# A change to a kernel

A Trainium2 kernel in raw Bass. Each change is traced through the code before it is run; then its result is given, and at the end why.

## The inputs

From the reference program:

~~~python
kernel_name = 'mk_pixart_seq_d4_seqx_r4_9c30e6'
~~~

The reference program's inputs, by name, type and shape:

~~~text
x: float32 [8, 256, 256]
cond_1024: float32 [8, 256]
ctx_768: float32 [8, 77, 192]
L0_xcond_ln1_w: float32 [256]
L0_xcond_ln1_b: float32 [256]
L0_xcond_g1_w: float32 [256, 256]
L0_xcond_g1_b: float32 [256]
L0_xcond_b1_w: float32 [256, 256]
L0_xcond_b1_b: float32 [256]
L0_xcond_ln2_w: float32 [256]
L0_xcond_ln2_b: float32 [256]
L0_xcond_g2_w: float32 [256, 256]
L0_xcond_g2_b: float32 [256]
L0_xcond_b2_w: float32 [256, 256]
L0_xcond_b2_b: float32 [256]
L0_xcond_sa_wq: float32 [256, 1024]
L0_xcond_sa_wkv: float32 [256, 2048]
L0_xcond_sa_wo: float32 [1024, 256]
L0_xcond_sa_bo: float32 [256]
L0_xcond_ca_lnc_w: float32 [192]
L0_xcond_ca_lnc_b: float32 [192]
L0_xcond_ca_wq: float32 [256, 1024]
L0_xcond_ca_wkv: float32 [192, 2048]
L0_xcond_ca_wo: float32 [1024, 256]
L0_xcond_ca_bo: float32 [256]
L0_xcond_ff_w1: float32 [256, 1024]
L0_xcond_ff_b1: float32 [1024]
L0_xcond_ff_w2: float32 [1024, 256]
L0_xcond_ff_b2: float32 [256]
L1_xcond_n1_w: float32 [256, 512]
L1_xcond_n1_b: float32 [512]
L1_xcond_n2_w: float32 [256, 512]
L1_xcond_n2_b: float32 [512]
L1_xcond_n3_w: float32 [256, 512]
L1_xcond_n3_b: float32 [512]
L1_xcond_q1: float32 [256, 1024]
L1_xcond_k1: float32 [256, 1024]
L1_xcond_v1: float32 [256, 1024]
L1_xcond_o1_w: float32 [1024, 256]
L1_xcond_o1_b: float32 [256]
L1_xcond_q2: float32 [256, 1024]
L1_xcond_k2: float32 [192, 1024]
L1_xcond_v2: float32 [192, 1024]
L1_xcond_o2_w: float32 [1024, 256]
L1_xcond_o2_b: float32 [256]
L1_xcond_ff_w1: float32 [256, 2048]
L1_xcond_ff_b1: float32 [2048]
L1_xcond_ff_w2: float32 [1024, 256]
L1_xcond_ff_b2: float32 [256]
L2_xcond_W_ada: float32 [256, 1536]
L2_xcond_b_ada: float32 [1536]
L2_xcond_W_qkv: float32 [256, 768]
L2_xcond_b_qkv: float32 [768]
L2_xcond_W_proj: float32 [256, 256]
L2_xcond_b_proj: float32 [256]
L2_xcond_W_ctx: float32 [192, 256]
L2_xcond_b_ctx: float32 [256]
L2_xcond_W_q: float32 [256, 256]
L2_xcond_W_k: float32 [256, 256]
L2_xcond_W_v: float32 [256, 256]
L2_xcond_W_out: float32 [256, 256]
L2_xcond_b_out: float32 [256]
L2_xcond_W_fc1: float32 [256, 1024]
L2_xcond_b_fc1: float32 [1024]
L2_xcond_W_fc2: float32 [1024, 256]
L2_xcond_b_fc2: float32 [256]
L3_xcond_ln1_w: float32 [256]
L3_xcond_ln1_b: float32 [256]
L3_xcond_ln2_w: float32 [256]
L3_xcond_ln2_b: float32 [256]
L3_xcond_ln3_w: float32 [256]
L3_xcond_ln3_b: float32 [256]
L3_xcond_Wqkv: float32 [256, 768]
L3_xcond_bqkv: float32 [768]
L3_xcond_Wos: float32 [256, 256]
L3_xcond_bos: float32 [256]
L3_xcond_Wq: float32 [256, 256]
L3_xcond_bq: float32 [256]
L3_xcond_Wk: float32 [192, 256]
L3_xcond_bk: float32 [256]
L3_xcond_Wv: float32 [192, 256]
L3_xcond_bv: float32 [256]
L3_xcond_Woc: float32 [256, 256]
L3_xcond_boc: float32 [256]
L3_xcond_W1: float32 [256, 1024]
L3_xcond_b1: float32 [1024]
L3_xcond_W2: float32 [1024, 256]
L3_xcond_b2: float32 [256]
L3_xcond_Wmod: float32 [256, 1536]
L3_xcond_bmod: float32 [1536]
~~~

## The kernel

This version passes the check below. Parts that the changes do not touch are left out, as marked.

~~~python
from contextlib import ExitStack
import concourse.bass as bass
from concourse import mybir
F32 = mybir.dt.float32
F16 = mybir.dt.float16
ALU = mybir.AluOpType
ACT = mybir.ActivationFunctionType
AXX = mybir.AxisListType.X
P = 128
B = 8
N = 256
D = 256
DT = D // P
TT = N // P
H = 16
M = 77
DC = 192
CP = DC // 2
FF = 4 * D
FT = FF // P
START = -1
RING = 2
HI, LO = 0, 1
class Stage:
    pass
def plan_stages():
    stages = []
    products = 2 * 4 + B
    units = tiles = rotated = pairs = key_heads = activations = splits = chunks = 0
    for layer in range(4):
        dh = 64 if layer < 2 else 16
        for kind in ("self", "cross", "ff"):
            st = Stage()
            st.index, st.layer, st.kind = len(stages), layer, kind
            st.dh, st.nt = dh, H * dh // P
            st.hpt = H // st.nt
            st.rope = layer == 0 and kind != "ff"
            st.product0, st.unit0, st.tile0, st.rotated0 = products, units, tiles, rotated
            st.norm0 = (B + 1) * st.index
            if kind == "ff":
                if layer == 1:
                    order = [(w, f) for f in range(FT) for w in ("gate", "up")]
                else:
                    order = [("gelu", f) for f in range(FT)]
                st.units = 0
            else:
                order = [("ctx", t) for t in range(2)] if (layer, kind) == (2, "cross") else []
                if st.rope:
                    items = [("raw", i) for i in range(2 * st.nt)]
                    order += items[:2]
                    for i in range(2 * st.nt):
                        order += [("rot", i)] + items[i + 2:i + 3]
                elif kind == "cross" and st.nt == 8:
                    order += [("q", 0), ("k", 0), ("q", 1), ("q", 2), ("k", 1), ("q", 3)]
                else:
                    order += [(w, t) for t in range(st.nt // 2) for w in ("q", "k")]
                st.key_tiles = 4 if kind == "cross" and st.nt == 8 else 2
# ... lines 58 to 64 stand in the diff
                if st.rope:
                    rotated += B * st.nt
            turned = [("h", d) for d in range(DT)]
            if kind == "ff":
                at = len(order) * 3 // 4
                order = order[:at] + turned[:1] + order[at:at + 1] + turned[1:] + order[at + 1:]
            else:
                order += turned
            if kind == "ff":
                st.head = []
                order += [("out", t) for t in range(TT)]
            assert len(st.head) % 2 == 0
            assert len(order) % 2 == 0
            st.order = order
            st.place = {p: i for i, p in enumerate(order)}
            st.paired = [p for p in order if p[0] in ("ctx", "q", "k", "v")]
            st.pair0, st.key0, st.act0 = pairs, key_heads, activations
            pairs += B * len(st.paired)
            if kind == "ff":
                activations += B * FT
            else:
                key_heads += B * H
            products += DT + B * len(order)
            if kind != "ff":
                products += len(st.head) + TT
            st.columns = {"self": 3 * DT * st.nt * P + st.nt * D, "cross": 3 * DT * st.nt * P + st.nt * D,
                          "ff": (2 if layer == 1 else 1) * DT * FF + FT * D}[kind]
            if (layer, kind) == (2, "cross"):
                st.columns += 2 * D
            stages.append(st)
    for st in stages:
        ahead = {"self": [2], "cross": [2], "ff": [2]}[st.kind]
        if st.index == 0:
            ahead = [1, 2]
        st.jobs = [stages[st.index + a] for a in ahead if st.index + a < len(stages)]
        st.split0, st.chunk0 = splits, chunks
        splits += B if st.jobs else 0
        chunks += B * len(st.jobs)
    return stages
def high(st, b, what):
    return b * len(st.paired) + (st.pair0 + st.paired.index(what) + 1)
def made(st, b, what):
    if b is START:
        return st.product0 + what[1] + 1
    if what[0] == "out" and st.kind != "ff":
        return b * len(st.order) + (st.product0 + DT + len(st.order) + st.place[what] + 1)
    return b * len(st.order) + (st.product0 + DT + st.place[what] + 1)
def used(st, b, what):
    if b is START:
        return (st.product0 + what[1]) // 2
    if what[0] == "out" and st.kind != "ff":
        return b * (len(st.order) // 2) + (st.product0 + DT + len(st.order) + st.place[what]) // 2
    return b * (len(st.order) // 2) + (st.product0 + DT + st.place[what]) // 2
def wait_stream(engine, product_taken, st, b):
    for tok in range(TT):
        engine.wait_ge(product_taken[bank_of(st, ("out", tok))], used(st, b, ("out", tok)) + 1)
def bank_of(st, what):
    return st.place[what] % 2
def build(nc, A, out):
    STAGES = plan_stages()
    with ExitStack() as ctx:
        def sb(name, shape):
            return ctx.enter_context(nc.sbuf_tensor(name, shape, F32))
        def psum(name, shape):
            return ctx.enter_context(nc.psum_tensor(name, shape, F32))
        def sem(name):
            return ctx.enter_context(nc.semaphore(name))
        x = sb("x", [P, B + 1, TT, D])
        weights_at = {"self": sb("self_w", [P, 8192]), "cross": sb("cross_w", [P, 8192]), "ff": sb("ff_w", [P, 6144])}
        staging = sb("staging", [P, 1536])
# ... lines 135 to 139 left out
        keys_r, values_r = sb("keys", [P, H * N]), sb("values", [P, TT * H * P])
        tall_r = sb("tall", [P, 8 * N])
        keys = keys_r[:].bitcast(F16).rearrange("p (h part n) -> p h part n", h=H, part=2)
        values = pair(values_r, TT, H, P)
# ... lines 144 to 151 left out
        xn = sb("xn", [P, TT, D])
# ... lines 153 to 181 left out
        bn = sb("bn", [P, TT, 6])
# ... lines 183 to 185 left out
        mv = sb("mv", [P, TT, 2])
        var_eps = sb("var_eps", [P, TT])
        rstd = sb("rstd", [P, TT])
        minus_half = sb("minus_half", [P, 8])
        epsilons = sb("epsilons", [P, 2, TT])
# ... lines 191 to 212 left out
        product_made = sem("product_made")
        product_taken = [sem("product_taken0"), sem("product_taken1")]
# ... lines 215 to 254 left out
        def mask(st, j):
            c = V["mask2" if st.hpt == 2 else "mask8"] + j
            return vec[:, c:c + 1]
        def bias_of(st, what):
            name = f"{st.kind}_{what}b{st.layer}"
            return name if name in V else None
        def split_weights(st):
            w = weights_at[st.kind][:].bitcast(F16)
            half = weights_at[st.kind].shape[1]
            return [w[:, 0:half], w[:, half:2 * half]]
        def weights(st):
            n, found = st.nt * P, []
            for w in split_weights(st):
                cuts = [w[:, i * DT * n:(i + 1) * DT * n].rearrange("p (k n) -> p k n", k=DT) for i in range(3)]
                at = 3 * DT * n
                o = w[:, at:at + st.nt * D].rearrange("p (t n) -> p t n", t=st.nt)
                c = w[0:CP, at + st.nt * D:at + st.nt * D + 2 * D].rearrange("p (k n) -> p k n", k=2) \
                    if (st.layer, st.kind) == (2, "cross") else None
                found.append((*cuts, o, c))
            return found
        def ff_weights(st):
            f = FF * (2 if st.layer == 1 else 1)
            return [(w[:, 0:DT * f].rearrange("p (k n) -> p k n", k=DT),
                     w[:, DT * f:DT * f + FT * D].rearrange("p (t n) -> p t n", t=FT)) for w in split_weights(st)]
        def value_slots(st, part, kt, half, rows_n):
            v = values[0:rows_n, part, kt]
            if st.value_cuts == 1 or st.hpt == 2:
                dims = [[st.hpt * P, H // st.value_cuts // st.hpt], [P + st.dh, st.hpt], [1, st.dh]]
            else:
                dims = [[P + st.dh, 8], [1, st.dh]]
            return bass.AP(tensor=v.tensor, offset=v.offset + half * 8 * P, ap=[list(v.ap[0])] + dims)
        def value_source(st, ap):
            if st.value_cuts == 1 or st.hpt == 2:
                return ap.rearrange("p (t j e) -> p t j e", j=st.hpt, e=st.dh)
            return ap.rearrange("p (j e) -> p j e", e=st.dh)
        def row_width(st):
            return N if st.kind == "self" else M
        def n_rows(st):
            return TT if st.kind == "self" else 2 * TT
        def summed_when(st, b, i):
            return b * (2 * st.nt) + (2 * st.rotated0 + RING + i + 1)
        def keys_when(st, b, h):
# ... lines 297 to 310 stand in the diff
            return (u if st.kind == "self" else 2 * u) // st.hpt
        def ends_tile(st, u):
            return u == st.units - 1 or unit_tile(st, u + 1) != unit_tile(st, u)
        def starts_tile(st, u):
            return u == 0 or unit_tile(st, u - 1) != unit_tile(st, u)
        def next_steps(st):
            if st.kind == "self":
                return (4, 5), 6, (7, 8), (9, 10), 11
            return (0, 0), 1, (2, 3), (4, 5), 6
        def head_part(st, step):
            many = 4 if st.rope else 1
            at = (step - st.units) * many
            return st.head[at:] if step == st.units + 4 else st.head[at:at + many]
        def late_tiles(st):
            if st.nt == 2:
                return []
            return list(range(st.nt - 2 if st.rope else st.nt - st.key_tiles, st.nt))
        block = ctx.enter_context(nc.Block())
        @block.sync
        def _(sp):
            for name, dst in (("ident", ident), ("vectors", vec)):
                sp.dma_start(dst[:], A[name]).then_inc(consts_in, 16)
            sp.dma_start(cond[:, 0], A["cond_t"]).then_inc(consts_in, 16)
            sp.dma_start(mod_w[0], A["mod_w0"].rearrange("(k p) n -> p k n", p=P)).then_inc(mod_w_in[0], 16)
            sp.dma_start(ctx_tok, A["ctx"]).then_inc(ctx_in, 16)
            for i in range(4):
                sp.dma_start(first_w[i], A["w0"][:, 2048 * i:2048 * (i + 1)]).then_inc(first_w_in[i], 16)
            sp.dma_start(x[:, 0:B], A["x"].rearrange("b (t p) d -> p b t d", p=P)).then_inc(x_in, 16)
            for name, dst in (("rot_m", rot_m[:]), ("cos_t", cos_t[:]), ("sin_t", sin_t[:])):
                sp.dma_start(dst, A[name]).then_inc(consts_in, 16)
            for layer in range(1, 4):
                sp.dma_start(mod_w[layer], A[f"mod_w{layer}"].rearrange("(k p) n -> p k n", p=P)).then_inc(mod_w_in[layer], 16)
            for st in STAGES:
                layer = st.layer
                if st.kind == "self":
                    if layer >= 2:
                        sp.wait_ge(bias_added, STAGES[3 * layer - 3].norm0)
                    sp.dma_start(rows[:, layer % 2, :], A[f"rows{layer}"][0].partition_broadcast(P)).then_inc(rows_in[layer % 2], 16)
                if (layer, st.kind) == (0, "ff"):
                    wait_stream(sp, product_taken, STAGES[1], B - 1)
                    sp.dma_start(ctx_all[:, 0:B], A["ctx_t"]).then_inc(ctx_in, 16)
                if st.jobs:
# ... lines 353 to 361 left out
            with sp.Fori(0, B) as b:
                wait_stream(sp, product_taken, last, b)
# ... lines 364 to 366 left out
        def _(pe):
            def turn_hidden(st, b, width_tiles):
                pe.wait_ge(xn_made, b + (st.norm0 + 2))
                for d in width_tiles:
                    bank = bank_of(st, ("h", d)) if b is not START else d % 2
                    pe.wait_ge(product_taken[bank], used(st, b, ("h", d)))
                    for t in range(TT):
                        last = nc.tensor.transpose(prod[bank][:, t * P:(t + 1) * P],
                                                   xn[:, t, d * P:(d + 1) * P], ident[:])
                    last.then_inc(product_made, 1)
            def wait_taken(st, b, what):
                if b is START:
                    pe.wait_ge(product_taken[what[1] % 2], used(st, b, what) + 1)
                else:
                    pe.wait_ge(product_taken[bank_of(st, what)], used(st, b, what) + 1)
# ... lines 382 to 385 left out
            def modulation(layer, at):
# ... lines 387 to 391 left out
                for half in range(2):
                    if at:
                        pe.wait_ge(product_taken[half], at // 2)
                    for j in range(nm):
                        g = half * nm + j
                        for k in range(DT):
                            last = nc.tensor.matmul(prod[half][:, j * B:(j + 1) * B],
                                                    mod_w[layer][:, k, g * P:(g + 1) * P], c[:, k],
                                                    start=(k == 0), stop=(k == DT - 1))
                    last.then_inc(product_made, 1)
            def projections(st, b, whats):
# ... lines 403 to 407 left out
                for what in whats:
                    name, i = what
                    bank = bank_of(st, what)
# ... lines 411 to 416 left out
                    pe.wait_ge(product_taken[bank], used(st, b, what))
                    if name == "rot":
                        n = N if i < st.nt else width
                        nc.tensor.matmul(g[:, 0:n], rot_m[:], raw[:, i % 2, 0:n],
                                         start=True, stop=True).then_inc(product_made, 1)
                        continue
                    is_q = name == "q" or (name == "raw" and i < st.nt)
                    if name == "v":
# ... lines 425 to 432 left out
                        last.then_inc(product_made, 1)
# ... lines 434 to 440 left out
                    for j, t in enumerate(tiles):
                        cols = slice(t * P, (t + 1) * P)
                        for k in range(2):
                            if name == "ctx":
                                left, right = [wc[p][:, k, cols] for p in range(2)], [ctx_b[:, p, k] for p in range(2)]
                            elif is_q:
# ... lines 447 to 451 left out
                    last.then_inc(product_made, 1)
            def unit_scores(st, b, u):
# ... lines 454 to 462 left out
                for qt in range(TT):
# ... lines 464 to 470 left out
            def unit_turn(st, b, u):
# ... lines 472 to 474 left out
                for i in range(2):
                    for qt in range(TT):
                        dst = slice(i * N + qt * P, i * N + (qt + 1) * P)
                        if st.kind == "self":
                            last = nc.tensor.transpose(o[:, dst], probs[:, u % 4, qt * N + i * P:qt * N + (i + 1) * P],
                                                       ident[:])
                        else:
                            r = (qt * 2 + i) * w
                            last = nc.tensor.transpose(o[0:M, dst], probs[:, u % 4, r:r + w], ident[:])
                last.then_inc(turned_made, 1)
            def unit_values(st, b, u):
                t = unit_tile(st, u)
                if u == 0:
                    wait_taken(st, b, ("v", st.values - 2))
                    wait_taken(st, b, ("v", st.values - 1))
                if starts_tile(st, u):
                    pe.wait_ge(heads_taken, b * st.nt + (st.tile0 + t + 1))
                pe.wait_ge(turned_taken, b * st.units + (st.unit0 + u + 1))
                n_keys = min(P, row_width(st))
                for i in range(2):
                    v = [values[:, p, i, u] if st.kind == "self" else values[0:M, p, 0, 2 * u + i] for p in range(2)]
                    last = product(heads_out[t % 2][:, 0:N], v,
                                   [probs_t[0:n_keys, u % 2, p, i * N:(i + 1) * N] for p in range(2)],
                                   starts_tile(st, u) and i == 0, ends_tile(st, u) and i == 1)
                if ends_tile(st, u):
                    last.then_inc(heads_made, 1)
            def project_out(st, b, token_tiles):
                wo = [part[3] for part in weights(st)]
                for tok, t in [(tok, t) for tok in token_tiles for t in range(st.nt)]:
                    bank = bank_of(st, ("out", tok))
                    if tok == 0:
                        pe.wait_ge(heads_taken, b * st.nt + (st.tile0 + t + 1 + RING))
                    if t == 0:
                        pe.wait_ge(product_taken[bank], used(st, b, ("out", tok)))
                    last = product(prod[bank][:, 0:D], [tall[:, p, t, tok * P:(tok + 1) * P] for p in range(2)],
                                   [wo[p][:, t] for p in range(2)], t == 0, t == st.nt - 1)
                    if t == st.nt - 1:
                        last.then_inc(product_made, 1)
            def wait_inputs(st, b):
                if st.kind == "cross":
                    pe.wait_ge(ctx_copied, b + ((st.layer * (B + 1)) + 1))
                pe.wait_ge(hidden_made, b + (st.norm0 + 1))
            def first_projections(st):
                wait_inputs(st, 0)
# ... lines 519 to 530 stand in the diff
                        if s == st.units:
                            wait_inputs(st, b + 1)
                        projections(st, b + 1, head_part(st, s))
                    if s >= 4:
                        unit_values(st, b, s - 4)
                    if 2 <= s < st.units + 2:
                        unit_turn(st, b, s - 2)
                    if s in next_steps(st)[3]:
                        turn_hidden(st, b, [next_steps(st)[3].index(s)])
                if last:
                    wait_taken(st, b, ("h", 0))
                    wait_taken(st, b, ("h", 1))
                    pe.sem_inc(product_made, len(st.head))
                    project_out(st, b, range(TT))
                else:
                    projections(st, b + 1, head_part(st, st.units + 4))
            def feed_forward(st, b):
                w = ff_weights(st)
                pe.wait_ge(hidden_made, b + (st.norm0 + 1))
                for what in st.order:
                    name, f = what
                    if name == "h":
                        turn_hidden(st, b, [f])
                    if name in ("h", "out"):
                        continue
                    bank = bank_of(st, what)
                    at = f + (FT if name == "gate" else 0)
                    pe.wait_ge(product_taken[bank], used(st, b, what))
                    for k in range(DT):
                        last = product(prod[bank][:, 0:N], [w[p][0][:, k, at * P:(at + 1) * P] for p in range(2)],
                                       [hidden[:, p, k] for p in range(2)], k == 0, k == DT - 1)
                    last.then_inc(product_made, 1)
                for tok in range(TT):
                    bank = bank_of(st, ("out", tok))
                    pe.wait_ge(product_taken[bank], used(st, b, ("out", tok)))
                    for f in range(FT):
                        if tok == 0:
                            pe.wait_ge(act_made, b * FT + (st.act0 + f + 1 + 2 * RING))
                        last = product(prod[bank][:, 0:D], [tall[:, p, f, tok * P:(tok + 1) * P] for p in range(2)],
                                       [w[p][1][:, f] for p in range(2)], f == 0, f == FT - 1)
                    last.then_inc(product_made, 1)
            pe.wait_ge(consts_in, 16 * 6)
            modulation(0, 0)
            for b in range(B):
                pe.wait_ge(cn_made, b + 1)
                pe.wait_ge(product_taken[b % 2], 1 + b // 2)
                for k in range(2):
                    last = nc.tensor.transpose(prod[b % 2][0:CP, k * M:(k + 1) * M],
                                               ctx_tok[:, b, k * CP:(k + 1) * CP], ident[0:M, 0:M])
                last.then_inc(product_made, 1)
            for layer in range(1, 4):
                modulation(layer, B + 2 * layer)
            for st in STAGES:
                turn_hidden(st, START, range(DT))
                if st.index == 0:
                    pe.wait_ge(first_split, 4)
                else:
                    splitter = [s for s in STAGES if st in s.jobs][0]
# ... lines 589 to 592 left out
                else:
                    first_projections(st)
                    attention(st, 0, first=True)
# ... lines 596 to 599 left out
        def _(act):
            def high_hidden(st, b):
                for d in range(DT):
                    bank = bank_of(st, ("h", d)) if b is not START else d % 2
                    act.wait_ge(product_taken[bank], used(st, b, ("h", d)) + 1)
                    nc.scalar.copy(hidden[:, HI, d], hidden32[:, d]).then_inc(hidden_high, 1)
            def projections(st, b, whats, late=None):
# ... lines 607 to 615 left out
                for what in whats:
# ... lines 617 to 619 left out
                    bank = bank_of(st, what)
                    g = prod[bank]
                    act.wait_ge(product_made, made(st, b, what))
                    if name == "raw":
                        n = N if i < st.nt else w
                        act.wait_ge(cos_made, cos_when(st, b, i - RING))
                        nc.scalar.copy(raw[:, i % 2, 0:n], g[:, 0:n]).then_inc(product_taken[bank], 1)
# ... lines 627 to 635 left out
                    elif name == "ctx":
# ... lines 637 to 651 left out
                                key_tile[:, many * i % 4:many * i % 4 + many, HI, 0:n]
                            last = nc.scalar.copy(o, g[:, 0:many * n].rearrange("p (j n) -> p j n", j=many))
                    last.then_inc(high_made, 1)
                if whats and whats[-1] == st.head[-1]:
                    while late:
                        high_sum()
            def split_chunks(st, b):
                if not st.jobs:
                    return
                act.wait_ge(chunk_in, b * (16 * len(st.jobs)) + 16 * (st.chunk0 + len(st.jobs)))
                at = 0
                for job in st.jobs:
                    c = job.columns // B
                    last = nc.scalar.copy(split_weights(job)[HI][:, bass.ds(b * c, c)], staging[:, at:at + c])
                    at += c
                last.then_inc(chunk_high, 1)
            def unit_exp(st, b, u):
                act.wait_ge(max_made, b * st.units + (st.unit0 + u + 1))
                w = row_width(st)
                for r in range(n_rows(st)):
                    last = nc.scalar.activation(probs[:, u % 4, r * w:(r + 1) * w], scores[u % 2][:, r * w:(r + 1) * w],
                                                ACT.Exp, bias=neg_max[:, u % 4, r:r + 1], scale=1.0,
                                                accum_out=sums[:, u % 4, r:r + 1])
                last.then_inc(exp_made, 1)
            def high_turned(st, b, u):
                act.wait_ge(turned_made, b * st.units + (st.unit0 + u + 1))
                n = min(P, row_width(st))
                nc.scalar.copy(probs_t[0:n, u % 2, HI], turned[u % 2][0:n]).then_inc(turned_high, 1)
            def high_heads(st, b, t):
                act.wait_ge(heads_made, b * st.nt + (st.tile0 + t + 1))
                bias = bias_of(st, "v")
                if bias:
                    last = nc.scalar.activation(tall[:, HI, t], heads_out[t % 2][:, 0:N], ACT.Identity,
                                                bias=col(bias, t), scale=1.0)
                else:
                    last = nc.scalar.copy(tall[:, HI, t], heads_out[t % 2][:, 0:N])
                last.then_inc(heads_high, 1)
            def attention(st, b, first=False, last=False):
                late = []
                for s in range(st.units + 4):
                    if s == next_steps(st)[4]:
# ... lines 693 to 699 stand in the diff
                        unit_exp(st, b, s)
                    elif not last:
                        projections(st, b + 1, head_part(st, s), late)
                    if s >= 4 and ends_tile(st, s - 4):
                        high_heads(st, b, unit_tile(st, s - 4))
                if not last:
                    projections(st, b + 1, head_part(st, st.units + 4), late)
                if not st.rope:
                    split_chunks(st, b)
            def feed_forward(st, b):
                func = ACT.Gelu_apprx_tanh if st.layer == 2 else ACT.Gelu
                for what in st.order:
                    name, f = what
                    if name in ("up", "h", "out"):
                        continue
                    bank = bank_of(st, what)
                    at = f + (FT if name == "gate" else 0)
                    o = gated[:, f % 2] if name == "gate" else work[:, f % 4]
                    act.wait_ge(product_made, made(st, b, what))
                    if name == "gelu":
                        act.wait_ge(act_made, b * FT + (st.act0 + f + 1))
                    nc.scalar.activation(o, prod[bank][:, 0:N], func, bias=col(f"ff_b1_{st.layer}", at),
                                         scale=1.0).then_inc(product_taken[bank], 1)
                act.wait_ge(product_made, made(st, b, st.order[-3]))
                high_hidden(st, b)
                split_chunks(st, b)
            act.sem_inc(exp_made, RING)
            act.sem_inc(cos_made, RING)
            act.wait_ge(consts_in, 16 * 6)
            nc.scalar.activation(cond[:, 1], cond[:, 0], ACT.Exp, scale=-1.0).then_inc(silu_step, 1)
            for i in range(4):
                act.wait_ge(first_w_in[i], 16)
                nc.scalar.copy(split_weights(STAGES[0])[HI][:, 2048 * i:2048 * (i + 1)], first_w[i]).then_inc(first_high, 1)
            for st in STAGES:
                high_hidden(st, START)
                nc.scalar.activation(table_warm[:], minus_half[:, 0:1], ACT.Exp if st.kind != "ff" else
                                     ACT.Gelu_apprx_tanh if st.layer == 2 else ACT.Gelu)
                if st.kind == "ff":
                    with act.Fori(0, B) as b:
                        feed_forward(st, b)
                else:
                    projections(st, 0, st.head, [])
                    attention(st, 0, first=True)
# ... lines 743 to 746 left out
        def _(dve):
            def tokens_stats(st, b, t):
                i = nc.vector.bn_stats(bn[:, t], x[:, bass.ds(b + 1, 1), t])
                if t == TT - 1:
                    i.then_inc(bn_made, 1)
            def tokens_mean_var(st, b):
                dve.wait_ge(bn_made, b + (st.norm0 + 2))
                nc.vector.memset(wait_carrier[:], 0.0)
                for t in range(TT):
                    last = nc.vector.bn_aggr(mv[:, t], bn[:, t])
                last.then_inc(stats_made, 1)
            def tokens_normalise(st, b, t):
# ... lines 759 to 762 left out
                if t == TT - 1:
                    i.then_inc(xn_made, 1)
            def hidden_in_full(st, b, width_tiles):
                n = {"self": 0, "cross": 1, "ff": 2}[st.kind]
                for d in width_tiles:
                    bank = bank_of(st, ("h", d)) if b is not START else d % 2
                    dve.wait_ge(product_made, made(st, b, ("h", d)))
                    nc.vector.tensor_scalar(hidden32[:, d], prod[bank][:, 0:N],
                                            gain[:, st.layer, n, d, bass.ds(b + 1, 1)],
                                            shift[:, st.layer, n, d, bass.ds(b + 1, 1)],
                                            ALU.mult, ALU.add).then_inc(product_taken[bank], 1)
# ... lines 774 to 790 left out
            def projections(st, b, whats, late=None):
                w = row_width(st)
                heads_per_unit = H // st.units
                for what in whats:
                    name, i = what
                    bank = bank_of(st, what)
# ... lines 797 to 799 left out
                    if name == "rot":
                        n = N if i < st.nt else w
                        dve.wait_ge(product_taken[bank_of(st, ("raw", i))], used(st, b, ("raw", i)) + 1)
# ... lines 803 to 805 left out
                        dve.wait_ge(product_made, made(st, b, what))
                        nc.vector.tensor_tensor(by_sin[:, i % 2, 0:n], g[:, 0:n], sin_t[:, 0:n],
                                                ALU.mult).then_inc(product_taken[bank], 1)
# ... lines 809 to 820 left out
                    elif name == "ctx":
# ... lines 822 to 832 left out
                            o = [queries[:, p, 2 * i:2 * i + 2] if name == "q" else
                                 key_tile[:, many * i % 4:many * i % 4 + many, p, 0:n] for p in range(2)]
                            last = low(o[LO], g[:, 0:many * n].rearrange("p (j n) -> p j n", j=many), o[HI], None)
                    last.then_inc(product_taken[bank], 1)
                    if name == "k":
                        dve.wait_ge(product_taken[bank], used(st, b, what) + 1)
                        if st.nt == 2:
                            place_keys(st, b, range(2 * heads_per_unit))
                        else:
                            for t in range(st.key_tiles * i, st.key_tiles * (i + 1)):
                                if st.key_tiles * (i + 1) == st.nt:
                                    late.append(t)
                                else:
                                    place_keys(st, b, heads_of(st, t))
            def unit_max(st, b, u):
                dve.wait_ge(scores_made, b * st.units + (st.unit0 + u + 1))
                n = n_rows(st)
                s = scores[u % 2][:, 0:n * row_width(st)].rearrange("p (r w) -> p r w", r=n)
                nc.vector.tensor_reduce(neg_max[:, u % 4, 0:n], s, AXX, ALU.max, negate=True).then_inc(max_made, 1)
            def unit_recip(st, b, u):
                dve.wait_ge(exp_made, b * st.units + (st.unit0 + u + 1 + RING))
                n = n_rows(st)
                nc.vector.reciprocal(recips[:, u % 4, 0:n], sums[:, u % 4, 0:n]).then_inc(recip_made, 1)
            def low_turned(st, b, u):
                dve.wait_ge(turned_high, b * st.units + (st.unit0 + u + 1))
                n = min(P, row_width(st))
                low(probs_t[0:n, u % 2, LO], turned[u % 2][0:n], probs_t[0:n, u % 2, HI], None).then_inc(turned_taken, 1)
            def low_heads(st, b, t):
                dve.wait_ge(heads_high, b * st.nt + (st.tile0 + t + 1))
                bias = bias_of(st, "v")
                low(tall[:, LO, t], heads_out[t % 2][:, 0:N], tall[:, HI, t],
                    col(bias, t) if bias else None).then_inc(heads_taken, 1)
            def add_out(st, b, token_tiles):
                for tok in token_tiles:
                    dve.wait_ge(bias_added, b + (st.norm0 + 1))
                    what = ("out", tok)
                    bank = bank_of(st, what)
                    dve.wait_ge(product_made, made(st, b, what))
                    xs = x[:, bass.ds(b, 1), tok]
                    nc.vector.tensor_tensor(xs, prod[bank][:, 0:D].unsqueeze(1), xs, ALU.add)\
                        .then_inc(product_taken[bank], 1)
            def first_projections(st):
# ... lines 875 to 889 stand in the diff
                            tokens_stats(st, b, t)
                    if s == mean_var:
                        tokens_mean_var(st, b)
                    if s in normalise:
                        tokens_normalise(st, b, normalise.index(s))
                    if 1 <= s <= st.units:
                        unit_recip(st, b, s - 1)
                    if s < st.units:
                        unit_max(st, b, s)
                    if late:
                        late_keys(st, b, late)
                    if st.nt == 2 and s + 2 < st.units:
                        place_keys(st, b, range((s + 2) * H // st.units, (s + 3) * H // st.units))
                    if 3 <= s < st.units + 3:
                        low_turned(st, b, s - 3)
                    if s >= 5 and ends_tile(st, s - 5):
                        low_heads(st, b, unit_tile(st, s - 5))
                    if s in turn:
                        hidden_in_full(st, b, [turn.index(s)])
                    if s >= st.units and not last:
                        projections(st, b + 1, head_part(st, s), next_late)
                low_heads(st, b, st.nt - 1)
                if last:
                    for bank in range(2):
                        dve.wait_ge(product_taken[bank], used(st, b, ("h", bank)) + 1)
                        dve.sem_inc(product_taken[bank], len(st.head) // 2)
                else:
                    projections(st, b + 1, head_part(st, st.units + 4), next_late)
                    assert next_late == late_tiles(st)
                if last:
                    add_out(st, b, range(TT))
            def feed_forward(st, b):
                def low_act(f):
                    dve.wait_ge(act_high, b * FT + (st.act0 + f + 1))
                    nc.vector.tensor_tensor(tall[:, LO, f], work[:, f % 4], tall[:, HI, f],
                                            ALU.subtract).then_inc(act_made, 1)
                for what in st.order:
                    name, f = what
                    if name == "gate":
                        continue
                    if name == "h":
                        hidden_in_full(st, b, [f])
                        continue
                    if name == "out":
                        break
                    bank = bank_of(st, what)
                    if f == 0:
                        tokens_stats(st, b, 0)
                        tokens_stats(st, b, 1)
                    if f == 1:
                        tokens_mean_var(st, b)
                    if f in (2, 3):
                        tokens_normalise(st, b, f - 2)
                    if name == "up":
                        dve.wait_ge(product_made, made(st, b, what))
                        dve.wait_ge(product_taken[bank_of(st, ("gate", f))], used(st, b, ("gate", f)) + 1)
                        dve.wait_ge(act_made, b * FT + (st.act0 + f + 1))
                        nc.vector.scalar_tensor_tensor(work[:, f % 4], prod[bank][:, 0:N], col("ff_b1_1", f),
                                                       gated[:, f % 2], ALU.add, ALU.mult)\
                            .then_inc(product_taken[bank], 1)
                    dve.wait_ge(product_taken[bank], used(st, b, what) + 1)
                    nc.vector.tensor_copy(tall[:, HI, f], work[:, f % 4]).then_inc(act_high, 1)
                    if f:
                        low_act(f - 1)
                low_act(FT - 1)
                add_out(st, b, range(TT))
            def modulation(layer, at):
                nm = A[f"mod_w{layer}"].shape[1] // D
                for half in range(2):
                    dve.wait_ge(product_made, at + half + 1)
                    bias = vec[:, V[f"mod_b{layer}"] + half * nm:V[f"mod_b{layer}"] + (half + 1) * nm]
                    nc.vector.tensor_tensor(mod_sb[:, layer, half * nm:(half + 1) * nm],
                                            prod[half][:, 0:nm * B].rearrange("p (j b) -> p j b", b=B),
                                            bias.unsqueeze(2).to_broadcast([P, nm, B]),
                                            ALU.add).then_inc(product_taken[half], 1)
                dve.wait_ge(product_taken[0], at // 2 + 1)
                dve.wait_ge(product_taken[1], at // 2 + 1)
                groups = {0: [(0, 1), (0, 1), (2, 3)], 1: [(0, 1), (2, 3), (4, 5)]}.get(layer, [(1, 0), (3, 2), (5, 4)])
# ... lines 968 to 990 left out
            dve.sem_inc(heads_taken, RING)
            dve.sem_inc(keys_made, H)
# ... lines 993 to 1006 left out
            for b in range(B):
                dve.wait_ge(product_made, 2 + b + 1)
                nc.vector.tensor_copy(ctx_all[:, b], prod[b % 2][0:CP, 0:2 * M].rearrange("p (k m) -> p k m", k=2))\
                    .then_inc(product_taken[b % 2], 1)
            for bank in range(2):
                dve.wait_ge(product_taken[bank], 1 + B // 2)
# ... lines 1013 to 1021 left out
            for step in range(3):
                dve.wait_ge(silu_step, step + 1)
                if step == 0:
                    i = nc.vector.tensor_scalar(cond[:, 1], cond[:, 1], 1.0, None, ALU.add)
                elif step == 1:
# ... lines 1027 to 1034 left out
            for st in STAGES:
                if st.layer == 2 and st.kind == "self":
                    dve.wait_ge(values_zeroed, 2)
                if st.index:
                    wait_stream(dve, product_taken, STAGES[st.index - 1], B - 1)
                else:
                    dve.wait_ge(values_zeroed, 1)
                for t in range(TT):
                    tokens_stats(st, START, t)
                tokens_mean_var(st, START)
                for t in range(TT):
# ... lines 1046 to 1050 left out
                else:
                    first_projections(st)
                    attention(st, 0, first=True)
# ... lines 1054 to 1057 left out
        def _(pool):
            def carry_wait(i):
                nc.gpsimd.tensor_tensor(pool_carrier[:, i:i + 1], minus_half[:, 0:1], minus_half[:, 0:1], ALU.mult)
            def tokens_rstd(st, b):
# ... lines 1062 to 1065 left out
                nc.gpsimd.tensor_tensor(rstd[:], var_eps[:], minus_half[:, 0:TT], ALU.pow).then_inc(rstd_made, 1)
            def add_bias(st, b):
                pool.wait_ge(xn_made, b + (st.norm0 + 2))
                xs = x[:, bass.ds(b + 1, 1)]
                r = row(st, f"{st.kind}_ob").unsqueeze(1).unsqueeze(1).to_broadcast([P, 1, TT, D])
# ... lines 1071 to 1074 left out
            def rope(st, b):
# ... lines 1076 to 1081 left out
                for i in range(n2):
                    n = N if i < st.nt else row_width(st)
                    pool.wait_ge(cos_made, cos_when(st, b, i))
                    pool.wait_ge(product_taken[bank_of(st, ("rot", i))], used(st, b, ("rot", i)) + 1)
# ... lines 1086 to 1116 left out
            def attention(st, b, first=False, last=False):
# ... lines 1118 to 1139 left out
            pool.sem_inc(summed, RING)
            pool.sem_inc(act_made, 2 * RING)
            pool.sem_inc(chunk_split, 1)
# ... lines 1143 to 1157 left out
            for st in STAGES:
# ... lines 1159 to 1164 left out
                if st.kind == "ff" and st.layer == 1:
                    wait_stream(pool, product_taken, STAGES[st.index - 1], B - 1)
# ... lines 1167 to 1173 left out
                else:
                    if st.rope:
                        rope(st, 0)
                    attention(st, 0, first=True)
# ... lines 1178 to 1284 left out
~~~

## The check

Each version is built for the chip and then run in the instruction-level simulator with its race detector on. The run must end, and the outputs must be finite and agree with the reference within bounds. A version can fail by a data race, a semaphore race, a deadlock, NaN or inf, wrong values, a read of memory that it has not written, or a refusal by the build. The simulator fills memory that was never written with NaN and refuses most reads of bytes that still belong to an earlier tile.

## Change 1, to the kernel above

~~~diff
--- before.py
+++ after.py
@@ -58,7 +58,7 @@
                 st.value_cuts = 1 if st.nt == 2 and kind == "self" else 2
                 st.values = (TT if kind == "self" else 1) * st.value_cuts
                 st.head = order
-                order = order + [("out", t) for t in range(TT)] + [("v", c) for c in range(st.values)]
+                order = order + [("v", c) for c in range(st.values)] + [("out", t) for t in range(TT)]
                 st.units = H if kind == "self" else H // 2
                 units += B * st.units
                 tiles += B * st.nt
@@ -297,14 +297,17 @@
             return b * H + (st.key0 + H + h + 1)
         def tile_keys_when(st, b, t):
             return keys_when(st, b, (t + 1) * st.hpt - 1)
-        def values_at(st, step):
-            half = st.values // 2
-            first = 2 if st.nt == 2 else 3
-            return range(half) if step == first else range(half, st.values) if step == first + 1 else ()
-        def outs_at(st, step):
-            if st.nt == 2:
-                return range(TT) if step == 1 else ()
-            return [step - 2] if step in (2, 3) else ()
+        def fill_at(st, step):
+            values, outs = [("v", i) for i in range(st.values)], [("out", t) for t in range(TT)]
+            if st.kind == "self" and st.nt == 8:
+                steps = {1: values[:2], 2: values[2:], 3: outs[:1], 4: outs[1:]}
+            elif st.kind == "self":
+                steps = {1: values[:1], 2: values[1:], 3: outs}
+            elif st.nt == 8:
+                steps = {2: values + outs[:1], 3: outs[1:]}
+            else:
+                steps = {1: values, 3: outs}
+            return steps.get(step, [])
         def cos_when(st, b, i):
             return b * (2 * st.nt) + (2 * st.rotated0 + RING + i + 1)
         def unit_tile(st, u):
@@ -519,12 +522,17 @@
                 projections(st, 0, st.head)
                 wait_taken(st, 0, st.head[-2])
                 wait_taken(st, 0, st.head[-1])
-                pe.sem_inc(product_made, TT)
             def attention(st, b, first=False, last=False):
                 for s in range(st.units + 4):
-                    if not first:
-                        project_out(st, b - 1, outs_at(st, s))
-                    projections(st, b, [("v", i) for i in values_at(st, s)])
+                    for what in fill_at(st, s):
+                        if what[0] == "v":
+                            projections(st, b, [what])
+                        elif not first:
+                            project_out(st, b - 1, [what[1]])
+                        elif what[1] == TT - 1:
+                            wait_taken(st, b, ("v", st.values - 2))
+                            wait_taken(st, b, ("v", st.values - 1))
+                            pe.sem_inc(product_made, TT)
                     if s < st.units:
                         unit_scores(st, b, s)
                     elif not last:
@@ -693,7 +701,7 @@
                         high_hidden(st, b)
                     if s == st.units and st.rope:
                         split_chunks(st, b)
-                    projections(st, b, [("v", i) for i in values_at(st, s)])
+                    projections(st, b, [p for p in fill_at(st, s) if p[0] == "v"])
                     if 3 <= s < st.units + 3:
                         high_turned(st, b, s - 3)
                     if s < st.units:
@@ -875,15 +883,18 @@
                 late = []
                 projections(st, 0, st.head, late)
                 assert late == late_tiles(st)
-                for bank in range(2):
-                    dve.wait_ge(product_taken[bank], used(st, 0, st.head[bank - 2]) + 1)
-                    dve.sem_inc(product_taken[bank], TT // 2)
             def attention(st, b, first=False, last=False):
                 late, next_late = late_tiles(st), []
                 for s in range(st.units + 4):
-                    if not first:
-                        add_out(st, b - 1, outs_at(st, s))
-                    projections(st, b, [("v", i) for i in values_at(st, s)])
+                    for what in fill_at(st, s):
+                        if what[0] == "v":
+                            projections(st, b, [what])
+                        elif not first:
+                            add_out(st, b - 1, [what[1]])
+                        else:
+                            bank = bank_of(st, what)
+                            dve.wait_ge(product_taken[bank], used(st, b, ("v", st.values - TT + what[1])) + 1)
+                            dve.sem_inc(product_taken[bank], 1)
                     stats, mean_var, normalise, turn, _ = next_steps(st)
                     for t in range(TT):
                         if s == stats[t]:
~~~

### Trace

1. The hunks in order.
- `plan_stages`: the order of an attention stage becomes head, v, out, h instead of head, out, v, h. `st.head` is still the list before either is added. This moves `st.place`, and so `made` and `used` on `product_made` and `product_taken[0..1]`.
- `fill_at` replaces `values_at` and `outs_at`, moving the steps of v and out.
- PE: `first_projections` loses `sem_inc(product_made, TT)`; `attention` issues it at the second out when `first`.
- ACT: the v projections follow `fill_at`.
- DVE: the two-bank wait and increment move from `first_projections` into `attention`, one increment per out.

2. Numbers for stage 0 (self, layer 0, `st.nt` = 8). The head holds 16 raw and 16 rot products, 32 in all. `value_cuts` = 2, so `st.values` = 4. The new order has 32 + 4 + 2 + 2 = 40 entries: v at places 32 to 35, out at 36 and 37, h at 38 and 39. `product0` = 2*4 + 8 = 16, and adding DT gives 18. Place parity is kept: out 0 is on bank 0 and out 1 on bank 1.

3. First trip, b = 0. The head takes `product_made` to 50, and each `product_taken` to 25. Step 1 projects v0 and v1 (52), step 2 projects v2 and v3 (54). At step 3, out 0 on PE matches no branch, since `what[1] == TT - 1` is false. At step 4, PE waits for both last v products and then adds 2, giving 56. Question: can this increment overtake the v matmuls? `wait_taken(st, b, ("v", st.values - 2))` and its pair wait for DVE to have consumed them, and DVE waits for the products first. Closed.

4. DVE on the same trip. At step 3 it waits `product_taken[0] >= used(v2) + 1` = (18+34)//2 + 1 = 27, then increments to 28; step 4 does the same for bank 1 with v3, (18+35)//2 + 1 = 27. PE then needs `used(h, 0)` = (18+38)//2 = 28 at step 9. The counts meet, and no other engine takes a product of these banks between the waited value and the increment. First trip closes.

5. Middle trip, b = 3. Out of batch 2 is projected at steps 3 and 4. `used(st, 2, out 0)` = 2*20 + (18+40+36)//2 = 87. Before it, bank 0 has 9 + 3*20 = 69 from three batches, 16 from the head and 2 from v, which is 87. `made` = 2*40 + 18 + 40 + 36 + 1 = 175, and `product_made` is 18 + 120 + 32 + 4 = 174 before the matmul group and 175 after it. Exact.

6. Does moving the outs later let new heads overwrite `tall` while `project_out(b-1)` still reads it? In self with `nt` 8, two units make a tile, so PE ends tile 0 at s = 5, after the outs of steps 3 and 4 in its program order. The Trainium skill's TensorE page states that MATMULs start and complete in program order. ACT's `high_heads` waits for `heads_made`, so it follows those reads. For cross with `nt` 8 the tile ends at s = 4 and the outs are at 2 and 3. For `nt` 2 the out step is 3 and a tile needs several units. Closed in each shape.

7. Are v products ready before `unit_values` at s = 4? They are projected at steps 1 and 2, and `u == 0` waits both final v products. The ACT list filters `fill_at` to v in the same order as PE. Closed.

8. Last trip. The lines after the step loop are outside every hunk. On PE: `pe.sem_inc(product_made, len(st.head))` and then `project_out(st, b, range(TT))`. On DVE: per bank a wait for h, then `dve.sem_inc(product_taken[bank], len(st.head) // 2)`, and then `add_out(st, b, range(TT))`. Question: do these placeholders reach the place of out in a ninth batch? Formerly out stood directly after the head, so skipping the head sufficed. Now the v entries stand between.

9. Real values at b = 7. After eight batches, `product_made` = 18 + 320 = 338, and each `product_taken` = 169. The placeholders add 32 and 16, giving 370 and 185. PE in `project_out` waits, at `t == 0`, for `used(st, 7, ("out", 0))` = 7*20 + (18+40+36)//2 = 140 + 47 = 187. The semaphore holds 185.

10. Could something supply the missing 2? DVE's next increments of `product_taken` come from `add_out`, which first waits for `made(st, 7, ("out", 0))` = 280 + 18 + 40 + 36 + 1 = 375. `product_made` is 370, and only PE raises it, in the matmul PE has not issued. In the printed lines ACT takes products only after `made` waits, and at the next stage `high_hidden(st, START)` waits for START products PE cannot reach. Next-stage DVE work sits behind `add_out`. The circle is PE on bank 0 and DVE on `product_made`.

11. Is the last branch reached? The call with `last` is in left-out lines, but `attention` has the `if last` branch, and only it issues the out of batch 7. `products += len(st.head) + TT` in the plan likewise still counts no skipped v: the next `product0` is 372, while out's `made` targets are 375 and 376. All three untouched places agree on the old layout.

12. Other stages would miss by `st.values // 2` too: cross stages have 2 values, hence 1 per bank. No new operand shape or memory space appears, so the build has no new instruction form to judge.

13. Weighing: the first and middle trips balance exactly, and the reordered reads of `tall` are ordered by PE's program order and `heads_made`. The shortage at the end of stage 0 holds on every schedule: PE waits for 187 with 185 present, and DVE waits for 375 with 370 present. No output is formed before that. The forecast is a hang at the last batch of the first attention stage.

Verdict before the run: it deadlocks (chance of passing: 3 in 100).

### Result

The version deadlocked.

~~~text
DeadlockException: Deadlock detected!
simulate(): machine quiescent with 48 timeline(s) still parked — deadlock:
  core 0 I-12525: parked on SemWait { wait: SyncWait { sync_type: semaphore, id: 123, ant_name: Some("product_taken0"), wait_mode: sem_ge_imm, wait_value: Some(187), wait_reg: None }, receive_overhead_ns: 8 }
  core 0 I-16886: parked on SemWait { wait: SyncWait { sync_type: semaphore, id: 122, ant_name: Some("product_made"), wait_mode: sem_ge_imm, wait_value: Some(375), wait_reg: None }, receive_overhead_ns: 7 }
  core 0 I-22345: parked on SemWait { wait: SyncWait { sync_type: semaphore, id: 131, ant_name: Some("stats_made"), wait_mode: sem_ge_imm, wait_value: Some(10), wait_reg: None }, receive_overhead_ns: 35 }
[cut]
~~~

## Trying a fix

Step 9 found it: `product_taken0` is parked at 187 against 185, and `product_made` at 375 against 370. The last-trip placeholders skip only `len(st.head)`, not the `st.values` entries now before out. Both increments and the plan's `products` total must count them.

~~~diff
--- before.py
+++ after.py
@@ -87,5 +87,5 @@
             products += DT + B * len(order)
             if kind != "ff":
-                products += len(st.head) + TT
+                products += len(st.head) + st.values + TT
             st.columns = {"self": 3 * DT * st.nt * P + st.nt * D, "cross": 3 * DT * st.nt * P + st.nt * D,
                           "ff": (2 if layer == 1 else 1) * DT * FF + FT * D}[kind]
@@ -549,5 +549,5 @@
                     wait_taken(st, b, ("h", 0))
                     wait_taken(st, b, ("h", 1))
-                    pe.sem_inc(product_made, len(st.head))
+                    pe.sem_inc(product_made, len(st.head) + st.values)
                     project_out(st, b, range(TT))
                 else:
@@ -924,5 +924,5 @@
                     for bank in range(2):
                         dve.wait_ge(product_taken[bank], used(st, b, ("h", bank)) + 1)
-                        dve.sem_inc(product_taken[bank], len(st.head) // 2)
+                        dve.sem_inc(product_taken[bank], (len(st.head) + st.values) // 2)
                 else:
                     projections(st, b + 1, head_part(st, st.units + 4), next_late)
~~~

Stage 0 now reaches 338 + 36 = 374 and 169 + 18 = 187, so out lands on 375 and 376, and the next `product0` is 376. `st.values` is 4 or 2, so bank parity holds in every attention stage. The increments stay behind the waits for h. The risk is a fault in a later stage that the early hang hid, above all in left-out lines; the printed orders show none. Chance of passing: 88 in 100.

The patched version passed the check.

The pass confirms that the three counts balance through every stage in the simulator; the patched version was not run on a chip. No run tested a hunk alone, so the need for each is not proven by runs. In the cause, "Step 9 found it" covers only 187 against 185: 375 against 370 is step 10's, and the plan's total step 11's. The patch cures the fault and gives up no part of the change.

## Why change 1 failed

The rule comes from the code: `made` and `used` count products by place in `st.order`, so every entry that the last trip skips and that stands before out needs a placeholder increment. In the passing kernel out stood directly after the head, at place 32, so the head's placeholders alone reached it. A chip would very likely hang too (not run): the Trainium skill's page on debugging hangs lists unsatisfiable semaphore waits as a cause.

The trace in hindsight. Steps 8 to 10 decided it, and they hold: the targets 187 and 375 are both printed. Step 11 also foresaw the plan line that the patched version changes. It relied on a left-out call with `last`, and the message bears out that the branch is reached. The result also settles the doubt in step 10 whether another engine supplies the missing 2: none does. Step 12's shortage in other attention stages was not reached in the failing run; the patched version passes through those stages with `st.values` counted.

To carry over. When entries are reordered in a list whose positions define semaphore targets, recount every placeholder increment that skips part of the list, at the last trip as well as the first, and the running base of the next stage.
